# A change to a kernel

A Trainium2 kernel in raw Bass for eight cores. Each change is traced through the code before it is run; then its result is given, and at the end why.

## The inputs

The reference program's inputs, by name, type and shape, before any split over the cores:

~~~text
L0_attn_x: float32 [4, 4096, 1024]
L0_attn_qW: float32 [4, 256, 256]
L0_attn_qb: float32 [4, 256]
L0_attn_kW: float32 [4, 256, 256]
L0_attn_kb: float32 [4, 256]
L0_attn_vW: float32 [4, 256, 256]
L0_attn_vb: float32 [4, 256]
L0_attn_oW: float32 [4, 256, 256]
L0_attn_ob: float32 [4, 256]
L0_attn_J: float32 [1024]
L0_ffn_weight: float32 [1024, 1024]
L0_ffn_bias: float32 [1024]
L1_attn_Wq: float32 [1024, 1024]
L1_attn_bq: float32 [1024]
L1_attn_Wk: float32 [1024, 128]
L1_attn_bk: float32 [128]
L1_attn_Wv: float32 [1024, 128]
L1_attn_bv: float32 [128]
L1_attn_Wo: float32 [1024, 1024]
L1_attn_bo: float32 [1024]
L1_ffn_W_r: float32 [1024, 1024]
L1_ffn_W_k: float32 [1024, 1024]
L1_ffn_W_v: float32 [1024, 1024]
L1_ffn_mu_r: float32 [1024]
L1_ffn_mu_k: float32 [1024]
~~~

## The kernel

This version passes the check below. Parts that the changes do not touch are left out, as marked.

~~~python
import numpy as np
import ml_dtypes
import contextlib
import concourse.bass as bass
import concourse.mybir as mybir
from concourse.bass_utils import run_bass_kernel_spmd
F32 = mybir.dt.float32
BF16 = mybir.dt.bfloat16
F32R = mybir.dt.float32r
I32 = mybir.dt.int32
AF = mybir.ActivationFunctionType
ALU = mybir.AluOpType
AX = mybir.AxisListType
MAGIC = float(np.float32(1.5 * 2 ** 23))
D = 1024
SEQ = 4096
SPAN = 2176
NSL = SPAN // 128
QUAT_TAB = {
    (0, 0): (0, 1), (0, 1): (1, -1), (0, 2): (2, -1), (0, 3): (3, -1),
    (1, 0): (1, 1), (1, 1): (0, 1), (1, 2): (3, -1), (1, 3): (2, 1),
    (2, 0): (2, 1), (2, 1): (3, 1), (2, 2): (0, 1), (2, 3): (1, -1),
    (3, 0): (3, 1), (3, 1): (2, -1), (3, 2): (1, 1), (3, 3): (0, 1),
# ... lines 24 to 36 stand in the diff
        out += [("k", i, 0), ("k", i, 1), ("v", i, 0), ("v", i, 1)]
        if i < NT:
            out += [("q", i, 0), ("q", i, 1)]
    return out
def pv_plan():
    plan, due, last = {}, [], 0
    for m, (T, c, s) in enumerate(STEPS):
        last = max(last, m + (4 if s == 0 and m else 2))
        due.append(last)
    for m, n in enumerate(due):
        plan.setdefault(n, []).append(m)
    return plan
def b_plan():
# ... lines 50 to 113 stand in the diff
PAIR_AT = {"s": 0.0, "mx": 0.4, "ex": 1.38, "tp": 2.22, "pt": 2.93}
HALF_AT = {"pv": (10.29, 10.12), "na": (11.35, 10.59), "o": (13.86, 14.07), "z3": (14.17, 14.65),
           "r": (20.53, 19.33), "sga": (20.92, 21.67), "k": (22.42, 22.64), "relu": (23.77, 23.78),
# ... lines 117 to 120 left out
ENGINE = {"pe": ("s", "tp", "pv", "at", "o", "xt", "r", "k", "v"),
          "dve": ("mx", "na", "z3", "st3", "n3", "u", "st4", "n4"),
          "act": ("ex", "ate", "r3", "xte", "sga", "sg1", "sg2", "relu", "r4"),
          "pool": ("resl", "res", "mix", "sq", "z4"), "sp": ("st",)}
# ... lines 125 to 139 left out
class Counts:
# ... lines 141 to 143 left out
    def handle(self, sem):
        if sem not in self.handles:
            self.handles[sem] = self.stack.enter_context(self.nc.semaphore("S_" + sem))
            self.n[sem] = 0
        return self.handles[sem]
    def up(self, sem, *key, by=1):
        h = self.handle(sem)
        self.n[sem] += by
        self.value[(sem,) + key] = self.n[sem]
        return h, by
    def at(self, sem, *key):
        if self.known and (sem,) + key not in self.known:
            raise KeyError((sem,) + key)
        return self.handle(sem), self.known.get((sem,) + key, 1)
def build_program(known):
    nc = bass.Bass("TRN2", target_bir_lowering=False)
    def din(name, shape, dt=F32):
        return nc.dram_tensor(name, shape, dt, kind="ExternalInput").ap()
# ... lines 162 to 179 left out
    FWD = nc.dram_tensor("FWD", [128, 8 * D], BF16, kind="Internal").ap()
    OBD = nc.dram_tensor("OBD", [1, D], F32, kind="Internal").ap()
    Y2SP = nc.dram_tensor("Y2SP", [SPAN, D], BF16, kind="Internal").ap()
    YOUT = nc.dram_tensor("YOUT", [SPAN, D], F32, kind="ExternalOutput").ap()
    stack = contextlib.ExitStack()
    with (
        nc.sbuf_tensor("TY2", [128, 18496], F32) as TY2t,
        nc.sbuf_tensor("TY3", [128, 18944], F32) as TY3t,
        nc.sbuf_tensor("TE", [128, 20480], BF16) as TEt,
        nc.sbuf_tensor("TX", [128, 5120], F32) as TXt,
        nc.sbuf_tensor("BIASB", [128, 64], F32) as BIASB_t,
        nc.sbuf_tensor("SMALL", [128, 192], F32) as SMALL_t,
# ... lines 192 to 195 left out
    ):
        C = Counts(nc, stack, known)
        up, at = C.up, C.at
        TY2 = TY2t.ap(); TY3 = TY3t.ap(); TE = TEt.ap(); TX = TXt.ap()
        BIASB = BIASB_t.ap(); SMALL = SMALL_t.ap(); PALL = PALL_t.ap(); IDB = IDB_t.ap()
        def bview(t, byte_off, cols):
            return t.bitcast(BF16)[:, byte_off // 2:byte_off // 2 + cols]
        def fview(t, byte_off, cols):
            return t.bitcast(F32)[:, byte_off // 4:byte_off // 4 + cols]
        def PB(b, a, n, dt=None):
            if dt is not None:
                return PALL.bitcast(dt)[:, 1024 * b + a: 1024 * b + a + n]
            return PALL[:, 512 * b + a: 512 * b + a + n]
        def KB(c, a, n, p0=0, np_=128):
# ... lines 210 to 216 stand in the diff
        def QTB(sgn, w, ih, half):
            a = (0 if sgn > 0 else 2048) + (w * 2 + ih) * 256 + half * 128
            return bview(TE, 32768, 4096)[:, a:a + 128]
        VWB = bview(TE, 0, 8 * D)
        VPOS = bview(TY2, 61440, 2048)
        OPOS = bview(TY2, 57344, 2048)
        def OSTG(comp):
            return bview(TY2, 40960 + comp * 4096, 2048)
        VBST = fview(TY2, 36864, 1024)
        OBST = fview(TY2, 32768, 1024)
        OBROW = fview(TY2, 28672, 1024)
        def XA(p, c, a, n):
            if p == 0:
                return bview(TE, 16384, 4096)[:, c * 512 + a:c * 512 + a + n]
# ... lines 231 to 235 left out
        def QS(h, j, n):
            return bview(TY2, 65792 + h * 4096, 2048)[:, j * 512:j * 512 + n]
        WB = bview(TE, 0, 8 * D)
        def EXPS(m):
            return bview(TE, 16384, RING * 1024)[:, (m % RING) * 1024:(m % RING + 1) * 1024]
        OBB = fview(TE, 28672, 1024)
        def QB(c, a, n, p0=0, np_=128):
            return TE[p0:p0 + np_, 16384 + c * 512 + a:16384 + c * 512 + a + n]
        def Z(j):
# ... lines 245 to 256 stand in the diff
        XLAST = bview(TY3, 20480, D)
# ... lines 258 to 264 stand in the diff
        def V1(kc, n=1):
# ... lines 266 to 273 stand in the diff
            return bview(TY2, 51200 + ((8 * t + p) % 9) * 1536, 768)
        def PX(t, p):
            return bview(TY3, 24576 + (p % 4) * 1536, 768)
# ... lines 277 to 284 left out
        XK, SG, KA, AT1 = (bview(TY2, 65792 + 2048 * k, D) for k in range(4))
# ... lines 286 to 290 left out
        def DEN(t, a, n):
            return SMALL[:, (t % 2) * 16 + a:(t % 2) * 16 + a + n]
        def NEGM(t, a, n):
            return SMALL[:, 32 + (t % 2) * 16 + a:32 + (t % 2) * 16 + a + n]
        UNITS = a_units()
        NU = len(UNITS)
# ... lines 297 to 306 stand in the diff
            if j:
                return (T, j - 1)
            return (T - 1, TILES[T - 1][1] // 128 - 1) if T else ("w", 7)
        @block.sync
        def _(y):
            y.dma_start(out=SMALL[:, 0:8], in_=JV).then_inc(*up("jload", by=16))
            y.dma_start(out=SMALL[:, 8:16], in_=KB4).then_inc(*up("kb4", by=16))
            y.dma_start(out=VBST, in_=VBI.broadcast_to([128, D])).then_inc(*up("vbst", by=16))
            y.dma_start(out=SMALL[:, 16:24], in_=QB4).then_inc(*up("qb4", by=16))
            y.dma_start(out=OBST, in_=OBI.broadcast_to([128, D])).then_inc(*up("obst", by=16))
            for comp in range(4):
                y.wait_ge(*at("ostg", comp))
# ... lines 319 to 325 stand in the diff
                                in_=bview(TY2, 65792 + h * 4096, 2048).rearrange("p (c w) -> p c w", w=512)[:, :, 0:w]
                                ).then_inc(*up("qst%d" % h, i, by=16))
            def q_load(T, c):
                a, w = TILES[T]
                y.dma_start(out=QB(c, 0, w), in_=QD[c, :, a:a + w]).then_inc(*up("ql%d" % c, T, by=16))
            y.wait_ge(*at("qst0", NT - 1))
            y.wait_ge(*at("qst1", NT - 1))
            for c in range(8):
                q_load(0, c)
            for dst, src_ap in ((BIASB[:, 32:40], B1Q), (BIASB[:, 40:41], B1K)):
                y.dma_start(out=dst, in_=src_ap).then_inc(*up("b1", by=16))
            y.wait_ge(*at("obd"))
            y.wait_ge(*at("aev", UIDX[("k", 7, 1)], 3))
            y.dma_start(out=OBB, in_=OBD.broadcast_to([128, D])).then_inc(*up("obb", by=16))
            y.wait_ge(*at("aev", NU - 1, 3))
            y.dma_start(out=FBB, in_=FB.broadcast_to([128, D])).then_inc(*up("fbb", by=16))
            def beside(it):
                for name, *k in BP["sp"].get(it, ()):
                    if name == "fw":
                        if k[0] >= 4:
                            y.wait_ge(*at("quant", "w", k[0] - 4))
                        y.dma_start(out=Z(k[0]), in_=FW[128 * k[0]:128 * k[0] + 128, :]
                                    ).then_inc(*up("zl%d" % (k[0] % 4), "w", k[0], by=16))
                    elif name == "fwst":
                        y.wait_ge(*at("tev", "w", 7))
                        y.dma_start(out=FWD, in_=WB).then_inc(*up("fwst", by=16))
                    elif name == "wld":
                        T, which = k
                        y.wait_ge(*at("fwst"))
# ... lines 355 to 368 stand in the diff
                        r0 = TILES[T][0] + 128 * j
                        y.dma_start(out=Z(j), in_=XST[r0:r0 + 128, :]).then_inc(*up("zl%d" % j, T, j, by=16))
                    elif name == "y2":
# ... lines 372 to 382 stand in the diff
                                              ).then_inc(*up("x2_%d" % i, by=16))
            for n in range(NST):
                beside(n)
                T, c, s = STEPS[n]
                if s == SPP[T] - 1 and T + 1 < NT:
                    y.wait_ge(*at("sc", n))
                    q_load(T + 1, c)
            for it in BP["sp"]:
                if it >= NST:
                    beside(it)
            y.wait_ge(*at("y2sp", *LASTB))
            y.dma_start(out=B1BB, in_=B1O.broadcast_to([128, D])).then_inc(*up("b1o", by=16))
            y.dma_start(out=BAND, in_=BANDM).then_inc(*up("band", by=16))
            y.dma_start(out=MU[:, 0:8], in_=MUR).then_inc(*up("mu", by=16))
            y.dma_start(out=MU[:, 8:16], in_=MUK).then_inc(*up("mu", by=16))
            for name, t in CP["sp"]:
                y.wait_ge(*at("n4", t))
                y.dma_start(out=YOUT[128 * t:128 * t + 128, :], in_=Z4(t)).then_inc(*up("yout%d" % (t % 2), t, by=16))
# ... lines 401 to 403 left out
        def _(g):
            def table(dst, W_ap, sem):
                g.dma_start(out=dst.rearrange("p (w h c) -> p w h c", h=2, c=256),
                            in_=W_ap.rearrange("w (h p) c -> p w h c", p=128)).then_inc(*up(sem, by=16))
            def x_load(i):
# ... lines 409 to 411 left out
                if i >= 2:
                    kind = ("q" if i - 2 < NT else "v", i - 2, 1)
                    g.wait_ge(*at("amm", UIDX[kind], 3))
                for c in range(0, 8, 4):
                    g.dma_start(out=dst[:, c:c + 4, :], in_=src[:, c:c + 4, :]).then_inc(*up("x%d" % (i % 2), i, by=16))
# ... lines 417 to 422 left out
            g.dma_start(out=IDB, in_=IDENT).then_inc(*up("idb", by=16))
# ... lines 424 to 437 left out
            def weight(dst, W_ap, sem):
                g.dma_start(out=dst.rearrange("p (c n) -> p c n", c=8), in_=W_ap.rearrange("(c p) n -> p c n", p=128)
                            ).then_inc(*up(sem, by=16))
            def beside(it):
                for name, *k in BP["pool"].get(it, ()):
                    if name == "xb":
# ... lines 444 to 446 left out
                        g.tensor_tensor(Z(j), Z(j), OBB, ALU.add).then_inc(*up("xb", T, j))
                    elif name == "xf":
                        T, j = k
                        g.wait_ge(*at("fbb"))
                        g.wait_ge(*at("quant", T, j))
                        g.tensor_tensor(Z(j), Z(j), FBB, ALU.add).then_inc(*up("xf", T, j))
                    elif name == "w1qkv":
                        g.wait_ge(*at("sc", BASE[4] + 2 * SPP[4] - 1))
                        weight(W1QB, W1Q, "w1q")
                        g.wait_ge(*at("sc", BASE[4] + 3 * SPP[4] - 1))
                        weight(W1KB, W1K, "w1k")
# ... lines 458 to 473 stand in the diff
                if name == "resl":
                    if t >= 2:
                        g.wait_ge(*at("n3", t - 2))
                    else:
                        g.wait_ge(*at("pre", 3, 9))
                    g.dma_start(out=Z3(t), in_=Y2SP[128 * t:128 * t + 128, :]).then_inc(*up("resl%d" % (t % 2), t, by=16))
                elif name == "res":
                    g.wait_ge(*at("b1o"))
                    g.wait_ge(*at("resl%d" % (t % 2), t))
                    g.tensor_tensor(Z3(t), Z3(t), B1BB, ALU.add).then_inc(*up("res", t))
                elif name == "mix":
                    new, old = X3T(t)[:, :, 1:129], X3T(t)[:, :, 0:128]
# ... lines 486 to 492 left out
                    g.tensor_tensor(d3, new, old, ALU.subtract).then_inc(*up("dif", t))
                    g.wait_ge(*at("dif", t))
                    g.wait_ge(*at("mu"))
                    for i, (dst, name_) in enumerate(((XR, "rmm"), (XK, "kmm"))):
# ... lines 497 to 504 left out
                        g.tensor_tensor(dst.rearrange("p (c x) -> p c x", x=128), m3, old, ALU.add
                                        ).then_inc(*up("mix", t, i))
                elif name == "sq":
# ... lines 508 to 513 left out
                    g.tensor_tensor(KA[:, 512 * nh:512 * nh + 512], rl, rl, ALU.mult).then_inc(*up("sq2", t, nh))
                else:
                    g.wait_ge(*at("u", t, 0))
                    g.wait_ge(*at("u", t, 1))
                    g.tensor_tensor(Z4(t), Z4(t), X3(t), ALU.add).then_inc(*up("z4", t))
        @block.scalar
        def _(s):
            s.wait_ge(*at("jred"))
            s.activation(SMALL[:, 32:40], SMALL[:, 24:32], AF.Sin, accum_out=SMALL[:, 40:41]).then_inc(*up("sin"))
# ... lines 523 to 529 stand in the diff
                    s.wait_ge(*at("amm", u, j))
                    if j == 0:
                        s.wait_ge(*at("bias"))
# ... lines 533 to 535 left out
                    s.activation(SQ(h, j, n), PB(4 * (u % 2) + j, 0, n), AF.Square,
                                 bias=BIASB[:, col + oc:col + oc + 1]).then_inc(*up("sq", u, j))
# ... lines 538 to 541 left out
            def rstd_b(name, T, j):
                base = 96 + 16 * j if name == "r1" else 160
                var = SMALL[:, base + 13:base + 14]
# ... lines 545 to 547 left out
                s.activation(var, var, AF.Exp, scale=-0.5).then_inc(*up(name, T, j))
            def beside(it):
                for name, T, j in BP["act"].get(it, ()):
# ... lines 551 to 564 stand in the diff
            s.wait_ge(*at("cv"))
            for m in range(NST):
# ... lines 567 to 573 stand in the diff
                if it >= NST:
                    beside(it)
            s.wait_ge(*at("y2sp", *LASTB))
            for name, t, *k in CP["act"]:
                if name == "ex":
                    p, = k
                    s.wait_ge(*at("mx", t, p))
                    for hh in (0, 1):
                        c = 2 * p + hh
                        if hh == 0 and 8 * t + p >= 4:
                            s.wait_ge(*at("tp", t if p > 3 else t - 1, (p - 4) % 8))
                        op = s.activation(PX(t, p)[:, hh * 384:hh * 384 + 384], PB(2 * (p % 2) + hh, 0, 384), AF.Exp,
                                          bias=NEGM(t, c, 1), scale=1.0, accum_out=DEN(t, 8 * hh + p, 1))
                    op.then_inc(*up("ex", t, p))
                elif name == "pt":
# ... lines 589 to 593 left out
                    s.activation(PT(t, p), PB(4 + tbank[("tp", t, p)], 0, 768, BF16), AF.Copy).then_inc(*up("pt1", t, p))
                elif name == "ate":
# ... lines 596 to 599 left out
                    s.activation(AT1, PB(4 + tbank[("at", t)], 0, D, BF16), AF.Copy).then_inc(*up("ate", t))
# ... lines 601 to 624 left out
                elif name == "relu":
# ... lines 626 to 629 left out
                    s.activation(RL[:, 512 * nh:512 * nh + 512], PB(6 + nh, 0, 512), AF.Relu).then_inc(*up("relu", t, nh))
# ... lines 631 to 638 left out
        def _(v):
            def chain(op):
                op.then_inc(*up("dv", C.n.get("dv", 0)))
                v.wait_ge(C.handle("dv"), C.n["dv"])
# ... lines 643 to 653 left out
            v.tensor_scalar(bview(TE, 28672, 2048), bview(TE, 24576, 2048), -1.0, None, ALU.mult).then_inc(*up("kneg"))
# ... lines 655 to 682 left out
            v.tensor_scalar(BIASB[:, 63:64], PB(4, 0, 1), 0.1 / 1024.0, None, ALU.mult).then_inc(*up("cv"))
# ... lines 684 to 694 left out
            v.tensor_scalar(bview(TE, 36864, 2048), bview(TE, 32768, 2048), -1.0, None, ALU.mult).then_inc(*up("qneg"))
            for u, (kind, i, h) in enumerate(UNITS):
                if kind == "v":
                    for j in range(4):
# ... lines 699 to 707 left out
                        v.tensor_tensor(VB(sub, a, 512), PB(4 * (u % 2) + j, 0, 512), VBB[:, a:a + 512], ALU.add
                                        ).then_inc(*up("aev", u, j))
                    if u == 3:
                        v.wait_ge(*at("opos"))
# ... lines 712 to 718 stand in the diff
                v.wait_ge(*at("sq", u, 3))
                v.tensor_tensor(SQ(h, 2, n), SQ(h, 2, n), SQ(h, 3, n), ALU.add).then_inc(*up("s23", u))
                v.wait_ge(*at("s01", u))
                v.wait_ge(*at("s23", u))
                v.tensor_tensor(SQ(h, 0, n), SQ(h, 0, n), SQ(h, 2, n), ALU.add).then_inc(*up("ssum", u))
                v.wait_ge(*at("rn", u))
                if kind == "q" and i:
                    v.wait_ge(*at("qst%d" % h, i - 1))
                for j in range(4):
                    oc = h + 2 * j
                    dst = KB(oc, 512 * i, n) if kind == "k" else QS(h, j, n)
                    v.scalar_tensor_tensor(dst, PB(4 * (u % 2) + j, 0, n), BIASB[:, col + oc:col + oc + 1], SQ(h, 0, n),
                                           ALU.add, ALU.mult).then_inc(*up("aev", u, j))
            def quant(T, j):
                z = Z(j)
                bmax, scl, rec = SMALL[:, 0:32], SMALL[:, 32:64], SMALL[:, 64:96]
                if T == "w":
                    v.wait_ge(*at("zl%d" % (j % 4), "w", j))
                else:
                    v.wait_ge(*at("n1", T, j))
# ... lines 739 to 757 left out
                op.then_inc(*up("quant", T, j))
                v.wait_ge(*at("quant", T, j))
            def add_stats(name, j, T, mm, base, base_ready):
                for nh in range(2):
# ... lines 762 to 764 left out
                    v.wait_ge(*at(mm, T, j, nh))
                    v.tensor_tensor(zh, PB(4 + nh, 0, 512), zh, ALU.add).then_inc(*up(name, T, j, nh))
                for nh in range(2):
                    v.wait_ge(*at(name, T, j, nh))
                    op = v.bn_stats(SMALL[:, base + 6 * nh:base + 6 * nh + 6], Z(j)[:, nh * 512:nh * 512 + 512])
                chain(op)
                v.bn_aggr(SMALL[:, base + 12:base + 14], SMALL[:, base:base + 12]
                          ).then_inc(*up("r1v" if name == "z1" else "r2v", T, j))
            def beside(it):
                for name, T, j in BP["dve"].get(it, ()):
                    if name == "quant":
                        quant(T, j)
                    elif name == "tev":
                        v.wait_ge(*at("tmm", T, j))
                        src = PB(4, 0, 1024, BF16)
                        if T == "w":
                            v.tensor_copy(WB.rearrange("p (c o) -> p c o", o=D)[:, :, j * 128:j * 128 + 128],
                                          src.rearrange("p (c o) -> p c o", o=128)).then_inc(*up("tev", T, j))
# ... lines 783 to 789 stand in the diff
                    elif name == "n1":
                        v.wait_ge(*at("r1", T, j))
                        v.tensor_scalar(Z(j), Z(j), SMALL[:, 108 + 16 * j:109 + 16 * j],
                                        SMALL[:, 109 + 16 * j:110 + 16 * j], ALU.subtract, ALU.mult
                                        ).then_inc(*up("n1", T, j))
# ... lines 795 to 802 stand in the diff
                            v.memset(V1(0), 0.0)
                            v.memset(V1(1 + NSL), 0.0).then_inc(*up("pads"))
                            v.wait_ge(*at("b1v"))
                        v.wait_ge(*at("pre", T, j))
                        v.tensor_tensor(V1(1 + 4 * T, w // 128).rearrange("p (c d) -> p c d", d=128),
                                        PB(pbank[(T, j)], 0, w).rearrange("p (c d) -> p c d", d=128),
                                        B1VB.unsqueeze(1).broadcast_to([128, w // 128, 128]), ALU.add
# ... lines 810 to 816 stand in the diff
                NM, DN = MQ[:, 0:w], TQ[:, 0:w]
# ... lines 818 to 830 stand in the diff
                for m in PV.get(n, ()):
                    T, c, s = STEPS[m]
                    if s == SPP[T] - 1:
                        att_out(T, c)
            for it in BP["dve"]:
                if it >= NST + 8:
                    beside(it)
            v.wait_ge(*at("y2sp", *LASTB))
            NA_FIRST = 0 if HALF_AT["na"][0] < HALF_AT["na"][1] else 1
            for name, t, *k in CP["dve"]:
# ... lines 841 to 847 left out
                elif name == "pt":
# ... lines 849 to 853 left out
                    v.tensor_copy(PT(t, p), PB(4 + tbank[("tp", t, p)], 0, 768, BF16)).then_inc(*up("pt0", t, p))
# ... lines 855 to 867 left out
                elif name == "z3":
# ... lines 869 to 872 left out
                    v.tensor_tensor(zh, PB(6 + nh, 0, 512), zh, ALU.add).then_inc(*up("z3", t, nh))
# ... lines 874 to 889 left out
                elif name == "n3":
# ... lines 891 to 893 left out
                    v.tensor_scalar(X3(t), Z3(t), SMALL[:, 140:141], SMALL[:, 141:142], ALU.subtract, ALU.mult
                                    ).then_inc(*up("n3", t))
                elif name == "u":
# ... lines 897 to 901 left out
                    v.tensor_tensor(Z4(t)[:, nh * 512:nh * 512 + 512], PB(6 + nh, 0, 512), SG[:, nh * 512:nh * 512 + 512],
                                    ALU.mult).then_inc(*up("u", t, nh))
                else:
                    v.wait_ge(*at("r4", t))
                    v.tensor_scalar(Z4(t), Z4(t), SMALL[:, 156:157], SMALL[:, 157:158], ALU.subtract, ALU.mult
                                    ).then_inc(*up("n4", t))
        @block.tensor
        def _(t):
            t.wait_ge(*at("sin"))
# ... lines 911 to 917 stand in the diff
                    t.wait_ge(*at("kneg"))
                elif u == 1:
                    t.wait_ge(*at("cv"))
                elif kind == "q" and i == 0:
# ... lines 922 to 924 left out
                for j in range(4):
                    if u >= 2:
                        t.wait_ge(*at("aev", u - 2, j))
                    dst = PB(4 * (u % 2) + j, 0, n)
                    for ic in range(8):
                        if kind == "v":
                            lhsT, rhs = XA(i % 2, ic, 128 * (2 * h + j // 2), 128), VWB[:, ic * D + 512 * (j % 2):
                                                                                      ic * D + 512 * (j % 2) + 512]
                        else:
                            w_idx, sgn = QUAT_TAB[(j, ic // 2)]
                            lhsT = (KTB if kind == "k" else QTB)(sgn, w_idx, ic % 2, h)
                            rhs = XA(i % 2, ic, 0, n)
                        op = t.matmul(dst, lhsT, rhs, start=(ic == 0), stop=(ic == 7))
                    op.then_inc(*up("amm", u, j))
            def scores(m):
                T, c, s = STEPS[m]
                w = TILES[T][1]
# ... lines 942 to 946 left out
                for x in range(k):
                    for hh in (0, 1):
                        op = t.matmul(PB(2 * (m % 2) + hh, x * w, w), KB(c, (s * k + x) * 128, 128, 64 * hh, 64),
                                      QB(c, 0, w, 64 * hh, 64), start=True, stop=True, tile_position=(64 * hh, 0))
                op.then_inc(*up("sc", m))
            def pv(m):
# ... lines 953 to 982 stand in the diff
                    bank[4 + nh] = (done, T, j, nh)
            def beside(it):
                for name, T, j, *part in BP["pe"].get(it, ()):
                    if name == "o":
# ... lines 987 to 993 stand in the diff
                        free(4)
                        for c in range(8):
                            op = t.transpose(PB(4, c * 128, 128, BF16), XD[:, c * 128:c * 128 + 128], IDB)
                        op.then_inc(*up("tmm", T, j))
                        bank[4] = ("tev", T, j)
# ... lines 999 to 1011 stand in the diff
                                    op = t.matmul(PB(pbank[(T, j)], 128 * x, 128), X2(T, ic, 128 * x, 128),
                                                  W1VB[:, 128 * ic:128 * ic + 128], start=(ic == 0), stop=(ic == 7))
                                else:
                                    lhsT = (W1KB[:, 128 * ic:128 * ic + 128] if j == 0 else
                                            W1QB[:, D * ic + 128 * (j - 2):D * ic + 128 * (j - 1)])
                                    op = t.matmul(PB(pbank[(T, j)], 0, w), lhsT, X2(T, ic, 0, w),
                                                  start=(ic == 0), stop=(ic == 7))
                        op.then_inc(*up("pre", T, j))
                    else:
# ... lines 1021 to 1027 stand in the diff
                    scores(n)
                if n == 1:
                    t.wait_ge(*at("aev", NU - 1, 3))
                for m in PV.get(n, ()):
                    pv(m)
                beside(n)
            for it in BP["pe"]:
                if it >= NST + 8:
                    beside(it)
# ... lines 1037 to 1044 stand in the diff
                free(6 + nh)
                for ic in range(8):
                    op = t.matmul(PB(6 + nh, 0, 512), lhs[:, 128 * ic:128 * ic + 128],
                                  weight[:, ic * D + nh * 512:ic * D + nh * 512 + 512], start=(ic == 0), stop=(ic == 7))
                op.then_inc(*up(name, t_, nh))
                bank[6 + nh] = done
            for name, t_, *k in CP["pe"]:
                if name == "s":
# ... lines 1053 to 1055 left out
                    for hh in (0, 1):
                        t.matmul(PB(2 * (p % 2) + hh, 0, 384), IDB, BAND, start=True, stop=False)
                    for hh in (0, 1):
                        op = t.matmul(PB(2 * (p % 2) + hh, 0, 384), Q1(p, 128 * t_, 128, 64 * hh, 64),
                                      K1(128 * t_, 384, 64 * hh, 64), start=False, stop=True, tile_position=(64 * hh, 0))
# ... lines 1061 to 1095 left out
                elif name == "o":
                    nh, = k
                    t.wait_ge(*at("ate", t_))
                    t.wait_ge(*at("w1o"))
                    square("omm1", t_, nh, AT1, W1OB, ("z3", t_, nh))
                elif name == "r":
                    nh, = k
                    t.wait_ge(*at("mix", t_, 0))
                    t.wait_ge(*at("wr"))
# ... lines 1105 to 1181 left out
~~~

## The check

Each version is built for the chip and then run in the instruction-level simulator with its race detector on. The run must end, and the outputs must be finite and agree with the reference within bounds. A version can fail by a data race, a semaphore race, a deadlock, NaN or inf, wrong values, a read of memory that it has not written, or a refusal by the build. The simulator fills memory that was never written with NaN and refuses most reads of bytes that still belong to an earlier tile.

## Change 1, to the kernel above

~~~diff
--- before.py
+++ after.py
@@ -24,13 +24,15 @@
 }
 BIAS_SGN = np.array([[1, -1, -1, -1], [1, 1, 1, -1], [1, -1, 1, 1], [1, 1, -1, 1]],
                     np.float32)
-TILES = [(0, 512), (512, 512), (1024, 512), (1536, 512), (2048, 128)]
+TILES = [(2048, 128), (0, 512), (512, 512), (1024, 512), (1536, 512)]
 NT = len(TILES)
 STEPS = [(T, c, s) for T, (a, w) in enumerate(TILES) for c in range(8) for s in range(32 * w // 512)]
 NST = len(STEPS)
 SPP = [32 * w // 512 for a, w in TILES]
 BASE = [sum(8 * SPP[t] for t in range(T)) for T in range(NT + 1)]
 RING = 6
+def q_tile(i):
+    return (i + 1) % NT
 def a_units():
     out = []
     for i in range(8):
@@ -50,64 +52,89 @@
     plan = {e: {} for e in ("pe", "dve", "act", "pool", "sp")}
     def put(e, it, *what):
         plan[e].setdefault(it, []).append(what)
-    def chunk(T, j, o, b, e1, e2):
+    def chunk(T, j, o, b, d):
         put("pool", o, "xb", T, j)
         for i in range(8):
-            put("pe", o + i, "o", T, j, i)
-        put("dve", o + 9, "z1", T, j)
-        put("act", o + min(14, e1 - 1), "r1", T, j)
-        put("dve", o + e1, "n1", T, j)
+            put("pe", o + d * i, "o", T, j, i)
+        z = o + 7 * d + 2
+        put("dve", z, "z1", T, j)
+        put("act", z + 2 + 2 * d, "r1", T, j)
+        put("dve", z + 3 + 3 * d, "n1", T, j)
         put("dve", b, "quant", T, j)
         put("pool", b + 8, "xf", T, j)
         put("pe", b + 10, "t", T, j)
         put("dve", b + 11, "tev", T, j)
         for i in range(8):
-            put("pe", b + 13 + i, "f", T, j, i)
-        put("dve", b + 22, "z2", T, j)
-        put("act", b + min(27, e2 - 1), "r2", T, j)
-        put("dve", b + e2, "n2", T, j)
-        put("sp", b + e2, "y2", T, j)
+            put("pe", b + 13 + d * i, "f", T, j, i)
+        z = b + 13 + 7 * d + 2
+        put("dve", z, "z2", T, j)
+        put("act", z + 3 + d, "r2", T, j)
+        put("dve", z + 2 + 3 * d, "n2", T, j)
+        put("sp", z + 2 + 3 * d, "y2", T, j)
     for k in range(8):
-        b = 8 + 16 * k
+        b = BASE[1] + 6 + 16 * k
         put("dve", b, "quant", "w", k)
         put("pe", b + 10, "t", "w", k)
         put("dve", b + 11, "tev", "w", k)
         put("sp", max(b - 60, 0), "fw", k)
-    put("sp", 140, "fwst")
-    put("sp", 150, "wld", 0, "o")
+    B = BASE[1] + 134
+    put("sp", B, "fwst")
+    put("sp", B + 2, "wld", 0, "o")
+    put("sp", B, "xld", 0, 0)
+    chunk(0, 0, B + 16, B + 42, 1)
+    put("sp", B + 25, "wld", 0, "f")
+    put("sp", B + 65, "wld", 1, "o")
     for j in range(4):
-        put("sp", 160, "xld", 0, j)
-    for T in range(1, NT):
+        put("sp", B + 71 if j == 0 else B, "xld", 1, j)
+    for T in range(2, NT):
         B = BASE[T]
-        if TILES[T][1] == 512:
-            for j, o in enumerate((10, 20, 36, 46)):
-                chunk(T - 1, j, B + o, B + 72 + 32 * j, 18, 33)
-            put("sp", B + 56, "wld", T - 1, "f")
-            put("sp", B + 192, "wld", T, "o")
-            for j in range(4):
-                put("sp", B + 106 + 32 * j, "xld", T, j)
-        else:
-            for j, o in enumerate((4, 12, 20, 28)):
-                chunk(T - 1, j, B + o, B + 34 + 20 * j, 14, 27)
-            put("sp", B + 37, "wld", T - 1, "f")
-            put("sp", B + 116, "wld", T, "o")
-            put("sp", B + 62, "xld", T, 0)
-    put("pool", BASE[NT - 1] + 17, "w1qkv")
-    put("pool", NST + 12, "w1o")
-    E = BASE[NT] + 58
-    put("pool", E + 41, "wr")
-    chunk(NT - 1, 0, E, E + 20, 14, 27)
-    put("sp", E + 9, "wld", NT - 1, "f")
-    for i in range(4):
-        put("sp", NST + 5 * i if i < 3 else E, "x2", i)
-        e = NST + 14 + 8 * i if i < 3 else E + 35
+        for j in range(4):
+            chunk(T - 1, j, B + 4 + 16 * j, B + 72 + 32 * j, 2)
+            put("sp", B + 110 + 32 * j, "xld", T, j)
+        put("sp", B + 67, "wld", T - 1, "f")
+        put("sp", B + 196, "wld", T, "o")
+    L = NT - 1
+    B = BASE[L]
+    put("pool", B + 66, "w1qkv")
+    put("sp", B + 220, "x2", 4)
+    for i in range(2):
+        put("sp", B + 230, "x2", i)
+    E = NST + 8
+    put("sp", E, "x2", 2)
+    put("sp", E + 2, "wld", L, "f")
+    put("pool", E + 3, "w1o")
+    put("pool", E + 30, "wr")
+    def prep(i, e, d):
         for oc in range(10):
-            put("pe", e + oc, "pre", i, oc)
-            put("dve" if oc == 1 else "act", e + oc, "prev", i, oc)
-    put("sp", E + 50, "x2", 4)
-    for oc in range(10):
-        put("pe", E + 60 + oc, "pre", 4, oc)
-        put("dve" if oc == 1 else "act", E + 60 + oc, "prev", 4, oc)
+            put("pe", e + d * oc, "pre", i, oc)
+            put("dve" if oc == 1 else "act", e + d * oc + 0.5, "prev", i, oc)
+    def last(j, o, n1, q, t, z2, n2):
+        put("pool", NST - 8 + 2 * j, "xb", L, j)
+        for i in range(8):
+            put("pe", o + 0.1 * i, "o", L, j, i)
+        put("dve", o + 2, "z1", L, j)
+        put("act", o + 2.6, "r1", L, j)
+        put("dve", n1, "n1", L, j)
+        put("dve", q, "quant", L, j)
+        put("pool", q + 8, "xf", L, j)
+        put("pe", q + 8.6, "t", L, j)
+        put("dve", t, "tev", L, j)
+        for i in range(8):
+            put("pe", t + 0.6 + 0.1 * i, "f", L, j, i)
+        put("dve", z2, "z2", L, j)
+        put("act", z2 + 3, "r2", L, j)
+        put("dve", n2, "n2", L, j)
+        put("sp", n2, "y2", L, j)
+    last(0, E + 0, E + 10, E + 12, E + 25, E + 36.2, E + 51)
+    last(1, E + 5, E + 25.2, E + 27, E + 38.5, E + 52.5, E + 65.2)
+    last(2, E + 18, E + 37.5, E + 42, E + 53, E + 65.5, E + 70.2)
+    last(3, E + 24.7, E + 52, E + 56.3, E + 66.5, E + 71, E + 75)
+    prep(4, E + 7.5, 1.0)
+    prep(0, E + 19.5, 1.75)
+    prep(1, E + 37.2, 1.75)
+    prep(2, E + 55, 1.75)
+    put("sp", E + 76, "x2", 3)
+    prep(3, E + 82, 1.75)
     for e in plan:
         plan[e] = {it: plan[e][it] for it in sorted(plan[e])}
     return plan
@@ -210,7 +237,7 @@
             return TY3.bitcast(BF16)[p0:p0 + np_, c * SEQ + a:c * SEQ + a + n]
         def VB(sub, a, n):
             return TY2.bitcast(BF16)[:, sub * D + a:sub * D + a + n]
-        ONEB = bview(TY2, 65536, 64)
+        ONEB = bview(TY2, 65536, 32)
         def KTB(sgn, w, ih, half):
             a = (0 if sgn > 0 else 2048) + (w * 2 + ih) * 256 + half * 128
             return bview(TE, 24576, 4096)[:, a:a + 128]
@@ -245,12 +272,17 @@
             return TX[:, (j % 4) * 1024:(j % 4 + 1) * 1024]
         FBB = TX[:, 4096:5120]
         def ATT(T, c):
-            k = (8 * T + c) % 10 * 512 if T < NT - 1 else 1024 + 128 * c
+            k = (8 * T + c - 8) % 10 * 512 if T else 4096 + 128 * c
             return bview(TY3, 65536, 5120)[:, k:k + TILES[T][1]]
         TQ = fview(TY2, 65792, 512)
         MQ = fview(TY2, 67840, 512)
         XD = bview(TY2, 69888, 1024)
         XDT = bview(TY2, 71936, 1024)
+        def Y2O(T, j):
+            return XDT if T < NT - 1 else bview(TY2, 51200 + 2048 * j, 1024)
+        FWB = bview(TY2, 34816, 8 * D)
+        def WFF(T):
+            return WB if T < NT - 1 else FWB
         W1QB = bview(TY3, 0, 8 * D)
         W1KB = bview(TY3, 16384, D)
         W1VB = bview(TY3, 18432, D)
@@ -258,7 +290,7 @@
         B1VB = fview(TY3, 22528, 128)
         def X2(i, ic, a, n):
             t = bview(TY3, 24576 + 8192 * i, 4096) if i < 4 else XLAST
-            w = TILES[i][1]
+            w = 512 if i < 4 else 128
             return t[:, ic * w + a:ic * w + a + n]
         def K1(a, n, p0=0, np_=128):
             return TY3.bitcast(BF16)[p0:p0 + np_, 28672 + a:28672 + a + n]
@@ -266,8 +298,8 @@
             return bview(TE, 32768 + kc * 256, n * 128)
         def Q1(c, a, n, p0=0, np_=128):
             return TY2.bitcast(BF16)[p0:p0 + np_, c * SPAN + a:c * SPAN + a + n]
-        W1OB = bview(TY2, 34816, 8 * D)
-        WRB = bview(TE, 0, 8 * D)
+        W1OB = bview(TE, 0, 8 * D)
+        WRB = bview(TY2, 34816, 8 * D)
         WKB = bview(TE, 16384, 8 * D)
         WVB = bview(TY3, 0, 8 * D)
         def PT(t, p):
@@ -297,10 +329,13 @@
         UIDX = {u: i for i, u in enumerate(UNITS)}
         PV = pv_plan()
         BP = b_plan()
-        pbank = {(i, oc): (10 * i + oc) % 4 for i in range(NT) for oc in range(10)}
+        PREP = [(i, oc) for i in (4, 0, 1, 2, 3) for oc in range(10)]
+        pbank = {w: n % 4 for n, w in enumerate(PREP)}
         CP = c_plan()
         tbank = {w: n % 2 for n, w in enumerate(w for w in CP["pe"] if w[0] in ("tp", "at", "xt"))}
         LASTB = (NT - 1, TILES[-1][1] // 128 - 1)
+        def weights_read(m):
+            return m if TILES[STEPS[m][0]][1] == 128 else m | 1
         def prev_chunk(T, j):
             if T == "w":
                 return ("w", j - 1) if j else None
@@ -319,7 +354,8 @@
                 y.dma_start(out=WOD[:, comp * 2048:(comp + 1) * 2048], in_=OSTG(comp)).then_inc(*up("wost", by=16))
             y.wait_ge(*at("obrow"))
             y.dma_start(out=OBD, in_=OBROW[0:1, :]).then_inc(*up("obd", by=16))
-            for i, (a, w) in enumerate(TILES):
+            for i in range(NT):
+                a, w = TILES[q_tile(i)]
                 for h in range(2):
                     y.wait_ge(*at("aev", UIDX[("q", i, h)], 3))
                     y.dma_start(out=QD[h:8:2, :, a:a + w].rearrange("c p w -> p c w"),
@@ -355,14 +391,14 @@
                         if which == "o":
                             y.wait_ge(*at("wost"))
                             if T:
-                                y.wait_ge(*at("fmm", T - 1, 3, 1))
+                                y.wait_ge(*at("fmm", T - 1, TILES[T - 1][1] // 128 - 1, 1))
                             y.dma_start(out=WB, in_=WOD).then_inc(*up("wld", T, which, by=16))
                         else:
-                            y.wait_ge(*at("omm", T, TILES[T][1] // 128 - 1, 1))
-                            y.dma_start(out=WB, in_=FWD).then_inc(*up("wld", T, which, by=16))
+                            y.wait_ge(*(at("omm", T, TILES[T][1] // 128 - 1, 1) if T < NT - 1 else at("pv", NST - 1)))
+                            y.dma_start(out=WFF(T), in_=FWD).then_inc(*up("wld", T, which, by=16))
                     elif name == "xld":
                         T, j = k
-                        if T:
+                        if T > 1 or T == 1 and j == 0:
                             y.wait_ge(*at("n2", T - 1, j))
                         else:
                             y.wait_ge(*at("quant", "w", 4 + j))
@@ -372,11 +408,11 @@
                         T, j = k
                         r0 = TILES[T][0] + 128 * j
                         y.wait_ge(*at("n2", T, j))
-                        y.dma_start(out=Y2SP[r0:r0 + 128, :], in_=XDT).then_inc(*up("y2sp", T, j, by=16))
+                        y.dma_start(out=Y2SP[r0:r0 + 128, :], in_=Y2O(T, j)).then_inc(*up("y2sp", T, j, by=16))
                     elif name == "x2":
                         i, = k
-                        a, w = TILES[i]
-                        y.wait_ge(*at("y2sp", i, w // 128 - 1))
+                        a, w = TILES[q_tile(i)]
+                        y.wait_ge(*at("y2sp", q_tile(i), w // 128 - 1))
                         y.wait_ge(*at("sc", BASE[4] + (4 + i if i < 4 else 3) * SPP[4] - 1))
                         y.dma_start_transpose((bview(TY3, 24576 + 8192 * i, 4096) if i < 4 else XLAST
                                                ).rearrange("p (c n) -> p c n", n=w), Y2SP[a:a + w, :]
@@ -458,16 +494,16 @@
                         weight(W1VB, W1V, "w1v")
                         g.dma_start(out=B1VB, in_=B1V.broadcast_to([128, 128])).then_inc(*up("b1v", by=16))
                     elif name == "w1o":
-                        g.wait_ge(*at("pvf", NT - 1, 7))
+                        g.wait_ge(*at("omm", NT - 1, 3, 1))
                         weight(W1OB, W1O, "w1o")
                     else:
-                        g.wait_ge(*at("fmm", NT - 1, 0, 1))
+                        g.wait_ge(*at("fmm", NT - 1, 3, 1))
                         weight(WRB, WRT, "wr")
             for it in BP["pool"]:
                 beside(it)
             g.wait_ge(*at("y2sp", *LASTB))
             weight(WKB, WKT, "wk")
-            g.wait_ge(*at("pre", NT - 1, 9))
+            g.wait_ge(*at("pre", 3, 9))
             weight(WVB, WVT, "wv")
             g.memset(X3T(1)[:, :, 128:129], 0.0).then_inc(*up("x3zero"))
             for name, t, *k in CP["pool"]:
@@ -523,7 +559,7 @@
             for u, (kind, i, h) in enumerate(UNITS):
                 if kind == "v":
                     continue
-                n = 512 if kind == "k" else TILES[i][1]
+                n = 512 if kind == "k" else TILES[q_tile(i)][1]
                 col = 8 if kind == "k" else 0
                 for j in range(4):
                     oc = h + 2 * j
@@ -551,14 +587,14 @@
                     if name != "prev":
                         rstd_b(name, T, j)
                         continue
-                    a, w = TILES[T]
+                    a, w = TILES[q_tile(T)]
                     s.wait_ge(*at("pre", T, j))
                     s.wait_ge(*at("b1"))
                     if j == 0:
                         dst, col = K1(128 + a, w), 40
                     else:
                         dst, col = Q1(j - 2, a, w), 30 + j
-                        if T == 0 and j == 2:
+                        if (T, j) == PREP[2]:
                             s.wait_ge(*at("pvf", NT - 1, 7))
                     s.activation(dst, PB(pbank[(T, j)], 0, w), AF.Identity, bias=BIASB[:, col:col + 1]
                                  ).then_inc(*up("prev", T, j))
@@ -567,7 +603,7 @@
                 beside(m)
                 s.wait_ge(*at("sc", m))
                 if m >= RING:
-                    s.wait_ge(*at("pv", m - RING))
+                    s.wait_ge(*at("pv", weights_read(m - RING)))
                 s.activation(EXPS(m), PB(2 * (m % 2), 0, 1024), AF.Exp, bias=BIASB[:, 63:64], scale=0.125
                              ).then_inc(*up("exp", m))
             for it in BP["act"]:
@@ -712,7 +748,7 @@
                         for comp in range(4):
                             big_weight(OSTG(comp), OPOS, comp).then_inc(*up("ostg", comp))
                     continue
-                n = 512 if kind == "k" else TILES[i][1]
+                n = 512 if kind == "k" else TILES[q_tile(i)][1]
                 col = 8 if kind == "k" else 0
                 v.wait_ge(*at("sq", u, 1))
                 v.tensor_tensor(SQ(h, 0, n), SQ(h, 0, n), SQ(h, 1, n), ALU.add).then_inc(*up("s01", u))
@@ -783,7 +819,7 @@
                         else:
                             p = prev_chunk(T, j)
                             if p[0] != "w":
-                                v.wait_ge(*at("y2sp", *p))
+                                v.wait_ge(*(at("y2sp", *p) if p[0] < NT - 1 else at("fmm", *p, 1)))
                             v.tensor_copy(XDT, src).then_inc(*up("tev", T, j))
                     elif name == "z1":
                         add_stats("z1", j, T, "omm", 96 + 16 * j, ("xb", T, j))
@@ -795,8 +831,8 @@
                     elif name == "z2":
                         add_stats("z2", j, T, "fmm", 160, ("xf", T, j))
                     elif name == "prev":
-                        w = TILES[T][1]
-                        if T == 0:
+                        w = TILES[q_tile(T)][1]
+                        if (T, j) == PREP[1]:
                             v.wait_ge(*at("sc", NST - 1))
                             v.memset(K1(0, 128), 0.0)
                             v.memset(K1(128 + SPAN, 128), 0.0)
@@ -810,7 +846,7 @@
                                         ).then_inc(*up("prevv", T, j))
                     elif name == "n2":
                         v.wait_ge(*at("r2", T, j))
-                        v.tensor_scalar(XDT, Z(j), SMALL[:, 172:173], SMALL[:, 173:174], ALU.subtract, ALU.mult
+                        v.tensor_scalar(Y2O(T, j), Z(j), SMALL[:, 172:173], SMALL[:, 173:174], ALU.subtract, ALU.mult
                                         ).then_inc(*up("n2", T, j))
             def att_out(T, c):
                 w = TILES[T][1]
@@ -818,13 +854,20 @@
                 m = BASE[T] + (c + 1) * SPP[T] - 1
                 v.wait_ge(*at("pv", m))
                 v.tensor_copy(NM, PB(6, 0, w)).then_inc(*up("pvn", T, c))
-                v.tensor_copy(DN, PB(7, 0, w)).then_inc(*up("pvf", T, c))
+                chain(v.tensor_copy(DN, PB(7, 0, w)))
+                for q in range(4):
+                    other = 32 * (q ^ 1)
+                    op = v.tensor_tensor(DN[32 * q:32 * q + 32, :], PB(7, 0, w)[other:other + 32, :],
+                                         DN[32 * q:32 * q + 32, :], ALU.add)
+                op.then_inc(*up("pvf", T, c))
                 v.wait_ge(*at("pvf", T, c))
                 chain(v.reciprocal(DN, DN))
-                old = 8 * T + c - 10 if T < NT - 1 else 8 * (T - 2)
-                if old >= 0:
+                old = 8 * T + c - 10
+                if T == 2 and c < 2:
+                    v.wait_ge(*at("omm", 0, 0, 1))
+                elif old >= 8:
                     v.wait_ge(*at("omm", old // 8, TILES[old // 8][1] // 128 - 1, 1))
-                v.tensor_tensor(ATT(T, c)[:, 0:w], NM, DN, ALU.mult).then_inc(*up("att", T, c))
+                v.tensor_tensor(ATT(T, c), NM, DN, ALU.mult).then_inc(*up("att", T, c))
                 v.wait_ge(*at("att", T, c))
             for n in range(NST + 8):
                 beside(n)
@@ -911,7 +954,7 @@
             t.wait_ge(*at("vset"))
             t.matmul(PB(4, 0, 1), ONEF, SMALL[:, 40:41], start=True, stop=True).then_inc(*up("csum"))
             for u, (kind, i, h) in enumerate(UNITS):
-                n = TILES[i][1] if kind == "q" else 512
+                n = TILES[q_tile(i)][1] if kind == "q" else 512
                 if kind == "k" and h == 0:
                     t.wait_ge(*at("x%d" % (i % 2), i))
                 if u == 0:
@@ -953,30 +996,40 @@
                 T, c, s = STEPS[m]
                 w = TILES[T][1]
                 k = 512 // w
+                first, last = s == 0, s == SPP[T] - 1
                 t.wait_ge(*at("exp", m))
-                if s == 0 and m:
-                    t.wait_ge(*at("pvf", T if c else T - 1, (c - 1) % 8))
+                if first and m:
+                    t.wait_ge(*at("pvn", T if c else T - 1, (c - 1) % 8))
                 for x in range(k):
-                    first, last = s == 0 and x == 0, s == SPP[T] - 1 and x == k - 1
                     for hh in (0, 1):
-                        t.matmul(PB(6, 0, w)[64 * hh:64 * hh + 64, :], VB(s * k + x, (2 * c + hh) * 64, 64),
-                                 EXPS(m)[:, hh * 512 + x * w:hh * 512 + x * w + w],
-                                 start=first, stop=last, tile_position=(0, 64 * hh))
+                        op = t.matmul(PB(6, 0, w)[64 * hh:64 * hh + 64, :], VB(s * k + x, (2 * c + hh) * 64, 64),
+                                      EXPS(m)[:, hh * 512 + x * w:hh * 512 + x * w + w],
+                                      start=(first and x == 0), stop=(last and x == k - 1), tile_position=(0, 64 * hh))
+                if k == 1:
+                    sums = [(m - 1, 0, m, 0)] if s % 2 else []
+                else:
+                    sums = [(m, x, m, x + 1) for x in range(0, k, 2)]
+                for n, (m0, x0, m1, x1) in enumerate(sums):
+                    if n == 0 and s < 2 and m > 1:
+                        t.wait_ge(*at("pvf", T if c else T - 1, (c - 1) % 8))
                     for hh in (0, 1):
-                        op = t.matmul(PB(7, 0, w)[64 * hh:64 * hh + 64, :], ONEB,
-                                      EXPS(m)[:, hh * 512 + x * w:hh * 512 + x * w + w],
-                                      start=first, stop=last, tile_position=(0, 64 * hh))
+                        for par, (mm, x) in enumerate(((m0, x0), (m1, x1))):
+                            a = 64 * hh + 32 * par
+                            op = t.matmul(PB(7, 0, w)[a:a + 32, :], ONEB,
+                                          EXPS(mm)[:, hh * 512 + x * w:hh * 512 + x * w + w],
+                                          start=(s < 2 and k == 1 or first and x0 == 0),
+                                          stop=(last and x1 == k - 1), tile_position=(0, a))
                 op.then_inc(*up("pv", m))
             bank = {4: ("aev", NU - 1, 0), 5: ("aev", NU - 1, 1)}
             def free(b):
                 if bank[b]:
                     t.wait_ge(*at(*bank[b]))
-            def product(name, T, j, i, lhs, done):
+            def product(name, T, j, i, lhs, weight, done):
                 nh = i // 4
                 if i % 4 == 0:
                     free(4 + nh)
                 for ic in (2 * (i % 4), 2 * (i % 4) + 1):
-                    op = t.matmul(PB(4 + nh, 0, 512), lhs(ic), WB[:, ic * D + nh * 512:ic * D + nh * 512 + 512],
+                    op = t.matmul(PB(4 + nh, 0, 512), lhs(ic), weight[:, ic * D + nh * 512:ic * D + nh * 512 + 512],
                                   start=(ic == 0), stop=(ic == 7))
                 if i % 4 == 3:
                     op.then_inc(*up(name, T, j, nh))
@@ -987,7 +1040,8 @@
                         if part[0] == 0:
                             t.wait_ge(*at("wld", T, "o"))
                             t.wait_ge(*at("att", T, 7))
-                        product("omm", T, j, part[0], lambda ic: ATT(T, ic)[:, 128 * j:128 * j + 128], "z1")
+                        product("omm", T, j, part[0], lambda ic: ATT(T, ic)[:, 128 * j:128 * j + 128],
+                                WB, "z1")
                     elif name == "t":
                         t.wait_ge(*at("quant", T, j))
                         t.wait_ge(*at("idb"))
@@ -999,13 +1053,14 @@
                     elif name == "pre":
                         if j == 0:
                             t.wait_ge(*at("x2_%d" % T))
-                        if T == 0 and j < 3:
+                        n = PREP.index((T, j))
+                        if n < 3:
                             t.wait_ge(*at(("w1k", "w1v", "w1q")[j]))
-                        if 10 * T + j >= 4:
-                            t.wait_ge(*at("prevv" if j == 5 else "prev", T if j > 3 else T - 1, (j - 4) % 10))
-                        elif j == 0:
+                        if n >= 4:
+                            t.wait_ge(*at("prevv" if PREP[n - 4][1] == 1 else "prev", *PREP[n - 4]))
+                        elif n == 0:
                             t.wait_ge(*at("exp", NST - 1))
-                        w = TILES[T][1]
+                        w = TILES[q_tile(T)][1]
                         for x in range(w // 128 if j == 1 else 1):
                             for ic in range(8):
                                 if j == 1:
@@ -1021,7 +1076,7 @@
                         if part[0] == 0:
                             t.wait_ge(*at("wld", T, "f"))
                             t.wait_ge(*at("tev", T, j))
-                        product("fmm", T, j, part[0], lambda ic: XDT[:, 128 * ic:128 * ic + 128], "z2")
+                        product("fmm", T, j, part[0], lambda ic: XDT[:, 128 * ic:128 * ic + 128], WFF(T), "z2")
             t.wait_ge(*at("aev", NU - 2, 3))
             for n in range(NST + 8):
                 if n < NST:
@@ -1037,8 +1092,8 @@
             t.wait_ge(*at("y2sp", *LASTB))
             t.wait_ge(*at("band"))
             t.wait_ge(*at("pads"))
-            t.wait_ge(*at("prev", NT - 1, 9))
-            t.wait_ge(*at("prevv", NT - 1, 1))
+            t.wait_ge(*at("prev", 3, 9))
+            t.wait_ge(*at("prevv", 3, 1))
             bank[6] = ("pvf", NT - 1, 7)
             bank[7] = ("pvf", NT - 1, 7)
             def square(name, t_, nh, lhs, weight, done):
~~~

### Trace

1. Inventory, in diff order.
- TILES puts the 128-wide tile first; `q_tile(i)` maps x tile to step tile.
- `b_plan` is rescheduled: `chunk` gets a stride, and `last`, `prep`, "w1o" and "wr" get new slots.
- ONEB shrinks to 32 columns. ATT slots change. `Y2O`, `FWB` and `WFF` are added.
- W1OB moves to TE 0 and WRB to TY2 34816.
- PREP and `weights_read` are new, and pbank is redefined.
- SP: qst, wld, xld, y2 and x2 use the new indices.
- Pool: "w1o" waits on omm(4,3,1), "wr" waits on fmm(4,3,1).
- Act: prev and the EXPS ring wait change.
- DVE: tev wait, prev, n2, and a four-part sum over bank 7.
- PE: pv in banks 6 and 7, product with a weight argument, pre order.

2. Tile numbers. SPP = 8, 32, 32, 32, 32. BASE = 0, 64, 320, 576, 832, and NST = 1088. q_tile(0)=1 is (0,512), and q_tile(4)=0 is (2048,128), so x tile 4's first 128 columns go to rows 2048 on. `q_load(0,c)` comes after `qst0`/`qst1` of NT-1, so QD for tile 0 is written. The mapping holds.

3. Denominators in bank 7. For width 512, sums run on odd s: s=1 starts and s=31 stops. Each (hh, par) writes its own quadrant a = 64hh+32par, so each start clears bits only there; the Trainium skill's PSUM page puts the zero region at bank × written quadrants. For width 128, k=4: pairs (0,1) and (2,3) start at s=0, x0=0 and stop at s=7, x1=3. DVE copies bank 7 to DN, chains, then adds quadrant q^1. Quadrants 0+1 give head 0 and 2+3 give head 1. Each add has one PSUM and one SBUF input. The sum is right.

4. Could PE overwrite bank 6 or 7 early? The first numerator waits for pvn of the previous column. The first sum waits for `pvf` under `s < 2 and m > 1`: at m=65 that is pvf(0,7), and at m=8 pvf(0,0). Both banks are covered.

5. EXPS ring. pv(m odd) reads EXPS(m-1). exp(m) waits pv((m-6)|1), at the latest pv(m-5). That pv is due by step m-1, since a due step is at most m'+4. No cycle arises among the printed lines.

6. ATT slots. Tile 0 uses elements 4096 to 5119, slots 8 and 9. Tile 1 uses slots 0 to 7. (2,0) and (2,1) take 8 and 9 after `at("omm", 0, 0, 1)`. (2,2) takes slot 0 with old=8, waiting omm(1,3,1), planned by 386, while att_out(2,2) comes about 417. This is ordered.

7. New buffers. FWB is TY2 34816 to 51200, loaded after pv(NST-1), so V is no longer read. Y2O(4,j) covers 51200 to 59392, disjoint from FWB and from Q1 (0 to 34816). W1OB over WB waits for omm(4,3,1), and tile 4's f products read FWB. tev(4,j) on XDT waits fmm(4,j-1,1), or y2sp(3,3) for j=0. The bytes are guarded.

8. y2sp in the last tile. Stores (4,0) to (4,3) may be in flight together, yet the only later waits need the full total. SP takes the y2sp(3,3) wait for x2 2 at slot E, before it issues y2(4,0). No partial count can satisfy them.

9. Queue order at the tail, with E = NST+8 = 1096. Does any in-order queue place a wait before the work that feeds it? Pool runs `for it in BP["pool"]: beside(it)` in sorted keys. `last` places xf at q+8: (4,0) at E+20, (4,1) at E+35, (4,2) at E+50, (4,3) at E+64.3. "w1o" is at E+3 and "wr" at E+30.

10. "w1o" first. It blocks Pool until omm(4,3,1), PE slot E+24.7 on. Before that PE needs t(4,0) at E+20.6 (quant(4,0) and z1(4,2), no xf), and bank 4 is freed by tev(4,0) at DVE E+25. xb for all four chunks sits at NST-8 to NST-2. PE reaches omm(4,3,1), so Pool is released and then issues xf(4,0). The early slot only delays xf(4,0).

11. "wr" next. Pool executes `g.wait_ge(*at("fmm", NT - 1, 3, 1))` at E+30, with xf(4,1), xf(4,2) and xf(4,3) still behind it. fmm(4,3,1) belongs to f parts at E+67.1 to E+67.8. They wait for tev(4,3), DVE slot E+66.5. DVE's earlier entries include z2(4,1) at E+52.5, called as `add_stats("z2", j, T, "fmm", 160, ("xf", T, j))`. Its base_ready argument is ("xf",4,1); the line consuming it is in the unprinted 762 to 764, but the parameter's only evident purpose is that wait, since z2 adds to the Z(j) that xf modifies in place.

12. Trip by hand. Pool: xf(4,0) done, then stuck on fmm(4,3,1). DVE: z2(4,0), tev(4,1), quant(4,2), n2(4,0), n1(4,3), then z2(4,1) stuck on xf(4,1). PE: f(4,1) done, then t(4,2) at E+50.6 does `free(4)` on z2(4,1,0) and sticks. So f(4,3) is never issued, and Pool never leaves "wr". The cycle is Pool wr → fmm(4,3,1) → PE t(4,2) → z2(4,1) → xf(4,1) → Pool. The old plan had one chunk here, with xf at E+28 before wr at E+41, and waited on fmm(4,0,1).

13. Remaining places. prep order on banks 0 to 3 follows PREP with waits four entries back. PREP[2] guards Q1 over V by pvf(4,7). SMALL at 160 is reused only after the preceding n2. x2 3 follows y2(4,3). No other failure shows.

14. Weighing. The cycle is fixed by the queue orders, so no schedule escapes it, and nothing found earlier yields a race or wrong value. The forecast is a hang in the tail of phase B, resting on the base_ready wait of z2.

Verdict before the run: it deadlocks (chance of passing: 4 in 100).

### Result

The version deadlocked.

~~~text
DeadlockException: Deadlock detected!
simulate(): machine quiescent with 5 timeline(s) still parked — deadlock:
  Core 0: PL waits for PE, PE waits for DVE, DVE waits for PL.
  Core 0: PL is stuck at I-484 (EventSemaphore, just before kernel.py:475): S_fmm (Sem133) is 30 and must be >= 34. PE I-22795 (Matmult, kernel.py:1032) would add 1, but comes 37 instructions after I-22758, where PE is stuck; 3 more instructions would add to it.
  Core 0: PE is stuck at I-22758 (EventSemaphore, just before kernel.py:1050): S_z2 (Sem233) is 28 and must be >= 29. DVE I-8725 (TensorTensor, kernel.py:802) would add 1, but comes 2 instructions after I-8723, where DVE is stuck; 5 more instructions would add to it.
  Core 0: DVE is stuck at I-8723 (EventSemaphore, just before kernel.py:802): S_xf (Sem158) is 14 and must be >= 15. PL I-488 (TensorTensor, kernel.py:488) would add 1, but comes 4 instructions after I-484, where PL is stuck; 2 more instructions would add to it.
  Core 0: SP is stuck at I-284 (EventSemaphore, just before kernel.py:411): S_n2 (Sem134) is 14 and must be >= 15. DVE I-8772 (TensorScalarPtr, kernel.py:849) would add 1, but comes 49 instructions after I-8723, where DVE is stuck; 2 more instructions would add to it.
  Core 0: ACT is stuck at I-4911 (EventSemaphore, just before kernel.py:599): S_pre (Sem166) is 28 and must be >= 29. PE I-22775 (Matmult, kernel.py:1072) would add 1, but comes 17 instructions after I-22758, where PE is stuck; 21 more instructions would add to it.
~~~

## Trying a fix

Step 12 found it: PL I-484 is "wr" holding fmm at 30 of 34, PE I-22758 is t(4,2) holding z2 at 28 of 29, and DVE I-8723 is z2(4,1) holding xf at 14 of 15. Let "wr" follow the last xf and keep its fmm wait.

~~~diff
--- before.py
+++ after.py
@@ -104,5 +104,5 @@
     put("sp", E + 2, "wld", L, "f")
     put("pool", E + 3, "w1o")
-    put("pool", E + 30, "wr")
+    put("pool", E + 68, "wr")
     def prep(i, e, d):
         for oc in range(10):
~~~

xf(4,3) sits at E+64.3 and the last f part at E+67.8, so Pool issues every xf before "wr" waits at E+68. "w1o" needs only omm(4,3,1), which no xf feeds. The fmm wait still guards FWB before WRB overwrites it. The other tail waits traced by slot close no cycle. The remaining risk is a hidden fault in the last phase, whose weight buffers moved and whose lines are partly left out. Chance of passing: 83 in 100.

The patched version passed the check.

The pass confirms the order: with "wr" at `E + 68`, every xf is issued before its wait. The patch cures the fault, keeps the fmm wait and gives up nothing the change needs; the patched version was not run on a chip. The forecast's "which no xf feeds" is too wide: wld(4,"o") waits for fmm(3,3,1), which comes after z2(3,2) and xf(3,2). Those xf precede "w1o", so its slot is sound.

## Why change 1 failed

Each engine runs its plan in key order, so a Pool entry that waits must stand behind every Pool entry that its awaited event needs. That rule is in the code. The Trainium skill's PSUM page gives the Pool queue as strict FIFO, and its debugging page lists unsatisfiable waits as a cause of hangs. Before the change a single tail chunk had its xf ahead of "wr". A chip would hang too (not run).

The trace in hindsight. The forecast was right. Steps 9, 11 and 12 decided it, and the slots they give hold when recounted.

Step 11 rested on left-out lines for the `base_ready` wait of `add_stats`; the message settles it, with DVE stuck on S_xf. Step 10's claim that the early "w1o" is released is settled too, since Pool is past it. Steps 3 to 8 and 13, on races and values, agree with the pass of the patched version, which changes one Pool slot.

To carry over. When a rescheduled plan splits a tail into several chunks and a weight load's wait moves to the last chunk, check that every entry on that engine's queue which feeds the awaited event, through the other engines as well, stands before the wait.
